# A change to a kernel

A Trainium2 kernel in raw Bass for eight cores. Each change is traced through the code before it is run; then its result is given, and at the end why.

## The inputs

From the reference program:

~~~python
kernel_name = 'mk_hybrid_d1_jaxref_1024_9a2c65'
~~~

The reference program's inputs, by name, type and shape, before any split over the cores:

~~~text
L0_attn_a_x: float32 [16, 2048, 1024]
L0_attn_a_w_q: float32 [1024, 1024]
L0_attn_a_w_k: float32 [1024, 1024]
L0_attn_a_w_v: float32 [1024, 1024]
L0_attn_a_w_o: float32 [1024, 1024]
L0_attn_b_Wqkv: float32 [1024, 3072]
L0_attn_b_bqkv: float32 [3072]
L0_attn_b_Wproj: float32 [1024, 1024]
L0_attn_b_bproj: float32 [1024]
L0_attn_b_gamma: float32 []
L0_ffn_G1_R: float32 [1, 32, 4, 32]
L0_ffn_G2_R: float32 [4, 16, 1, 16]
L0_ffn_G1_I: float32 [1, 32, 4, 32]
L0_ffn_G2_I: float32 [4, 16, 1, 16]
L0_ffn_bias_real: float32 [512]
L0_ffn_bias_imag: float32 [512]
~~~

## The kernel

This version passes the check below. Parts that the changes do not touch are left out, as marked.

~~~python
import contextlib
from math import factorial
import numpy as np
import concourse.bass as bass
import concourse.mybir as mybir
from concourse.bass_utils import run_bass_kernel_spmd
F32 = mybir.dt.float32
BF16 = mybir.dt.bfloat16
AF = mybir.ActivationFunctionType
ALU = mybir.AluOpType
AP = bass.AP
NCORE = 8
SEQ = 2
S = 2048
E = 1024
NT = 16
NPRE = 6
EPS = 1e-5
TWOPI_HI = np.float32(2 * np.pi)
D_HI = np.float32(np.float64(2 * np.pi) - np.float64(TWOPI_HI))
D_LO = np.float32(np.float64(2 * np.pi) - np.float64(TWOPI_HI) - np.float64(D_HI))
PI_HI = np.float32(np.pi)
INV2PI = np.float32(1.0 / np.float64(TWOPI_HI))
TP_A = float(np.float32(np.floor(np.float64(TWOPI_HI) * 512) / 512))
TP_B = float(np.float32(np.float64(TWOPI_HI) - np.float64(TP_A)))
TO_INT = 12582912.0
FREQ = [float(np.float32(np.float64(10000.0) ** (np.float64(i) / 32))) for i in range(32)]
CS = [float(np.float32((-1) ** k / factorial(2 * k + 1))) for k in range(11)]
CC = [float(np.float32((-1) ** k / factorial(2 * k))) for k in range(12)]
CVALS = [0.125, 0.03125, -0.5, -1.0]
ARENA = 210944
O_XT = 0
O_YQ = 32768
O_R3 = 65536
O_QK = O_R3
O_V = O_R3 + 32768
O_P = O_R3 + 57344
O_VB = O_R3
O_MQK = O_R3 + 32768
O_WVP = O_R3 + 49152
O_PT = O_R3 + 32768
O_XT4 = O_R3 + 49152
O_UREP = O_R3 + 53248
O_TQ = O_R3 + 55296
O_R4 = 135168
O_W = O_R4
O_STG = O_R4 + 24576
O_WO = O_R4
O_M = O_R4 + 16384
O_XH2 = O_R4 + 12288
O_STG2 = O_YQ + 24576
O_XS = O_R4 + 28672
O_TAB = 167936
O_XR = 184320
O_XH = 196608
O_TMP = 200704
O_R = 208896
XSLOT1 = [O_XR, O_XR + 4096, O_XR + 8192] + [O_QK + 16384 + i * 4096 for i in range(4)]
XSLOT2 = [O_YQ + i * 4096 for i in range(6)]
XSLOT = [O_XR, O_XR + 4096, O_XR + 8192, O_R3 + 65536]
XSLOTB = [O_XR, O_XR + 4096, O_XR + 8192, O_R3 + 57344, O_R3 + 61440]
class Tally:
    def __init__(self):
        self.n = {}
    def up(self, name, by=1):
        self.n[name] = self.n.get(name, 0) + by
        return self.n[name]
    def at(self, name):
        return self.n.get(name, 0)
SEMS = ("init", "bias", "xl0", "xl1", "xl2", "xl3", "xl4", "xl5", "xl6", "xe0", "xe1", "xe2", "xe3", "xe4", "xe5", "bn", "st1", "sta", "stb", "lg", "veps", "rsl", "rs1", "rsa", "rsb", "nm1", "nma", "nmb",
# ... lines 71 to 76 left out
def build_nc():
    nc = bass.Bass("TRN2", target_bir_lowering=False)
    def din(name, shape, dt=F32):
        return nc.dram_tensor(name, shape, dt, kind="ExternalInput").ap()
# ... lines 81 to 93 left out
    out_t = nc.dram_tensor("out", [SEQ, S, E], F32, kind="ExternalOutput").ap()
    xscr = nc.dram_tensor("xscr", [SEQ, S, E], F32, kind="Internal").ap()
    mscr = nc.dram_tensor("mscr", [128, 4, 1536], BF16, kind="Internal").ap()
    mqkscr = nc.dram_tensor("mqkscr", [128, 8, 1024], BF16, kind="Internal").ap()
    wvpscr = nc.dram_tensor("wvpscr", [128, 8, 1024], BF16, kind="Internal").ap()
    tabscr = nc.dram_tensor("tabscr", [2, 128, 512], F32, kind="Internal").ap()
    bbscr = nc.dram_tensor("bbscr", [1, E], F32, kind="Internal").ap()
    with contextlib.ExitStack() as es:
        def sb(name, shape, dt=F32):
            return es.enter_context(nc.sbuf_tensor(name, shape, dt))
        sem = {k: es.enter_context(nc.semaphore("s_" + k)) for k in SEMS}
# ... lines 105 to 124 left out
        ps = es.enter_context(nc.psum_tensor("ps", [128, 4096], F32))
# ... lines 126 to 128 left out
        def bv(off, n, p0=0, p1=128):
            return ar[p0:p1, off // 2:off // 2 + n]
        def fv(off, n, p0=0, p1=128):
            return ar[p0:p1, off // 2:off // 2 + 2 * n].bitcast(F32)
        def bank(b, n=512, at=0):
            return ps[:, b * 512 + at:b * 512 + at + n]
        def bankb(b):
            return psb[:, b * 1024:(b + 1) * 1024]
        def xt(c, tok, n):
            return bv(O_XT + (c * 2048 + tok) * 2, n)
        def yq(s, c, at=0, n=512):
            return bv(O_YQ + (s * 4096 + c * 512 + at) * 2, n)
        def mat(off, c, at, n):
            return bv(off + (c * 1024 + at) * 2, n)
        tq_ = [fv(O_TMP + i * 2048, 512) for i in range(4)]
        cosg, sing = fv(O_STG, 512), fv(O_STG + 2048, 512)
        twt = fv(O_P + 8192, 512)
        bprow = fv(O_R4 + 28672, 1024, 0, 1)
        bkrep = bv(O_XH + 2048, 1024)
        bvrep = bv(O_R, 1024)
        browf, browb = fv(O_TMP, 1024), fv(O_TMP + 4096, 1024)
        yraw, ysum = fv(O_XH, 512), fv(O_XH + 2048, 512)
        def stag(par, ab, off=O_STG):
            return bv(off + (par * 2 + ab) * 1024, 512)
        def front_stag(q, par, ab):
            return stag(par, ab, O_STG2 if q else O_STG)
        def x_first(q, i):
            return fv(XSLOT2[i % 6] if q else XSLOT1[i % 7], 1024)
        def xh_first(q, i):
            return (O_XH2 if q else O_XH) + i % 2 * 2048
        def sp_program(sy):
            n = Tally()
            stage = [0]
            def fence():
                stage[0] += 1
                for k in ("fPE", "fDVE", "fACT"):
                    sy.wait_ge(sem[k], stage[0])
            def shuffle(q, j):
                r = n.up("ro")
                par = (r - 1) % 2
                g, which, s = j // 8, (1 if j % 8 < 4 else 0), j % 4
                sy.wait_ge(sem["ro"], r)
                for hh in range(4):
                    base = O_QK + (((g % 2) * 2 + hh // 2) * 2 + which) * 4096 + s * 1024
                    for ab in range(1 if j < NPRE else 2):
                        p0 = (hh % 2) * 64 + ab * 32
                        sy.dma_start(out=bv(base, 512, p0, p0 + 32),
                                     in_=(front_stag(q, par, ab) if j < NPRE else stag(par, ab))[32 * hh:32 * hh + 32, :]).then_inc(sem[f"sh{par}"], 16)
            for q in range(SEQ):
                for i in range(0 if q else NT):
                    if i >= 7:
                        sy.wait_ge(sem["nm1"], i - 6)
                    sy.dma_start(out=fv(XSLOT1[i % 7], 1024), in_=x_in[q, i * 128:(i + 1) * 128, :]).then_inc(sem[f"xl{i % 7}"], 16)
                if q == 0:
                    sy.dma_start(out=bcol[:, :], in_=bcol_in[:, :]).then_inc(sem["bias"], 16)
                    sy.dma_start(out=lngc[:, :], in_=AP(gam.tensor, 0, [[0, 128], [1, 1]])).then_inc(sem["bias"], 16)
                    sy.dma_start(out=bprow[:, :], in_=bproj[0:1, :]).then_inc(sem["bprow"], 16)
                    for k, tab in ((1, sing), (0, cosg)):
                        sy.wait_ge(sem["tabg"], 2 - k)
                        sy.dma_start(out=tabscr[k], in_=tab).then_inc(sem["tabs"], 16)
                        sy.wait_ge(sem["tabs"], 16 * (2 - k))
                        for r in range(4):
                            sy.dma_start(out=fv(O_TAB + k * 8192, 2048, r * 32, r * 32 + 32),
                                         in_=AP(tabscr.tensor, k * 65536, [[512, 32], [16384, 4], [1, 512]])).then_inc(sem["tabl"], 16)
                for j in range(NPRE):
                    shuffle(q, j)
                if q == 0:
                    sy.wait_ge(sem["bbv"], 1)
                    sy.dma_start(out=bbscr[0:1, :], in_=bprow[:, :]).then_inc(sem["bbs"], 16)
                    sy.wait_ge(sem["pcv"], 16)
                    sy.dma_start(out=wvpscr[:, :, :], in_=bv(O_QK + 16384, 8192)).then_inc(sem["wvps"], 16)
                    sy.wait_ge(sem["wvps"], 16)
                for j in range(NPRE, 32):
                    shuffle(q, j)
                for par in range(2):
                    sy.wait_ge(sem[f"sh{par}"], 128 * 16 * (q + 1))
                sy.wait_ge(sem["vf"], 32 * (q + 1))
                if q == 0:
# ... lines 207 to 222 left out
                for i in range(NT):
                    sy.wait_ge(sem["pb"], q * 16 + i + 1)
                    sy.dma_start(out=xscr[q, i * 128:(i + 1) * 128, :], in_=fv(XSLOT[i % 4], 1024)).then_inc(sem[f"ss{i % 4}"], 16)
                    if i + 4 < NT:
# ... lines 227 to 244 left out
        def pool_program(g_):
            n = Tally()
            stage = [0]
            def fence():
                stage[0] += 1
                for k in ("fPE", "fDVE", "fACT"):
                    g_.wait_ge(sem[k], stage[0])
            def load_group(g):
                g_.dma_start(out=bv(O_W + (g % 2) * 12288, 6144), in_=wqkv_a[g]).then_inc(sem[f"wg{g % 2}"], 16)
            def load_mat(off, src, name):
                for h in range(4):
                    g_.dma_start(out=bv(off + h * 4096, 2048), in_=src[:, h * 2048:(h + 1) * 2048]).then_inc(sem[name], 16)
            def deviation(ab, slot):
                k, r = ab * 4 + slot * 2, ab * 2 + slot
                a = "ab"[ab]
                g_.wait_ge(sem["st" + a], n.up("st" + a))
                g_.tensor_scalar(out=rstd[:, r:r + 1], in0=mv[:, k + 1:k + 2], scalar1=float(EPS), scalar2=None,
                                 op0=ALU.add).then_inc(sem["veps"], 1)
                g_.wait_ge(sem["veps"], n.up("veps"))
                return g_.tensor_tensor(out=rstd[:, r:r + 1], in0=rstd[:, r:r + 1], in1=cpool[:, 2:3], op=ALU.pow)
            def deviation1(i):
                r = i % 4
                g_.wait_ge(sem["st1"], n.up("st1"))
                g_.tensor_scalar(out=rstd1[:, r:r + 1], in0=mv1[:, 2 * r + 1:2 * r + 2], scalar1=float(EPS), scalar2=None,
                                 op0=ALU.add).then_inc(sem["veps"], 1)
                g_.wait_ge(sem["veps"], n.up("veps"))
                g_.tensor_tensor(out=rstd1[:, r:r + 1], in0=rstd1[:, r:r + 1], in1=cpool[:, 2:3], op=ALU.pow).then_inc(sem["rsl"], 1)
                g_.wait_ge(sem["rsl"], n.up("rsl"))
                g_.tensor_scalar(out=nmr[:, r:r + 1], in0=mv1[:, 2 * r:2 * r + 1], scalar1=-1.0, scalar2=rstd1[:, r:r + 1],
                                 op0=ALU.mult, op1=ALU.mult).then_inc(sem["rs1"], 1)
            def value_ones():
                g_.memset(AP(ar, O_V // 2 + 64, [[ARENA // 2, 128], [192, 64], [1, 64]]), 1.0).then_inc(sem["vones"], 1)
# ... lines 277 to 292 left out
            for q in range(SEQ):
# ... lines 294 to 315 left out
                if q == 0:
                    g_.wait_ge(sem["qm"], NPRE)
                    g_.wait_ge(sem["nm1"], 16)
                    g_.wait_ge(sem["bb"], 1)
# ... lines 320 to 322 left out
                    for kc in range(4):
# ... lines 324 to 326 left out
                        for var in range(2):
                            acc = (real, imag)[var]
                            for c in range(4):
                                par = j % 2
                                a_, b_ = fv(O_XR + par * 4096, 512), fv(O_XR + par * 4096 + 2048, 512)
                                for jj in ((0, 1) if j == 0 else (j + 1,)):
                                    if jj < 32:
# ... lines 334 to 336 left out
                                        g_.dma_start(out=fv(o + 2048, 512), in_=bexp[vv, cc, kk * 128:(kk + 1) * 128, :]).then_inc(sem[f"mld{jj % 2}"], 16)
                                g_.wait_ge(sem[f"mld{par}"], 32 * (j // 2 + 1))
                                j += 1
                                if c == 0:
                                    g_.tensor_tensor(out=acc, in0=a_, in1=b_, op=ALU.mult).then_inc(sem["mm"], 1)
                                    g_.wait_ge(sem["mm"], n.up("mm"))
                                else:
                                    g_.tensor_tensor(out=prod, in0=a_, in1=b_, op=ALU.mult).then_inc(sem["mm"], 1)
                                    g_.wait_ge(sem["mm"], n.up("mm"))
                                    g_.tensor_tensor(out=acc, in0=acc, in1=prod, op=ALU.add).then_inc(sem["mm"], 1)
                                    g_.wait_ge(sem["mm"], n.up("mm"))
                        o1, o2, o3 = bv(O_R, 512), bv(O_R + 1024, 512), bv(O_R4 + 30720, 512)
                        if kc:
                            g_.wait_ge(sem["ms"], 48 * kc)
                        g_.tensor_copy(out=o1, in_=real).then_inc(sem["mo"], 1)
                        g_.tensor_tensor(out=prod, in0=real, in1=imag, op=ALU.add).then_inc(sem["mm"], 1)
                        g_.tensor_tensor(out=o3, in0=imag, in1=real, op=ALU.subtract).then_inc(sem["mo"], 1)
                        g_.wait_ge(sem["mm"], n.up("mm"))
                        g_.tensor_scalar(out=o2, in0=prod, scalar1=-1.0, scalar2=None, op0=ALU.mult).then_inc(sem["mo"], 1)
# ... lines 356 to 371 left out
                for i in range(NT + 2):
                    if i < NT:
                        deviation(0, i % 2).then_inc(sem["rsa"], 1)
                    if i < NT:
                        x_ = fv(XSLOT[i % 4], 1024)
                        g_.wait_ge(sem["nma"], 32 * q + i + 1)
                        g_.tensor_tensor(out=x_, in0=x_, in1=browf, op=ALU.add).then_inc(sem["pa"], 1)
                    if i >= 2:
                        x_ = fv(XSLOT[(i - 2) % 4], 1024)
                        g_.wait_ge(sem["nmb"], 16 * q + i - 1)
                        g_.tensor_tensor(out=x_, in0=x_, in1=browb, op=ALU.add).then_inc(sem["pb"], 1)
                    if 1 <= i <= NT:
                        deviation(1, (i - 1) % 2).then_inc(sem["rsb"], 1)
# ... lines 385 to 388 left out
                for i in range(NT):
# ... lines 390 to 397 left out
                    g_.wait_ge(sem["nma"], 32 * q + 16 + i + 1)
                    g_.tensor_tensor(out=x_, in0=x_, in1=browf, op=ALU.add).then_inc(sem["pa"], 1)
                    for k in ahead[1 if i < 15 else 0:]:
                        deviation1(k)
        def pe_program(t):
            n = Tally()
            stage = [0]
            def fence():
                stage[0] += 1
                t.drain().then_inc(sem["fPE"], 1)
                for k in ("fDVE", "fACT"):
                    t.wait_ge(sem[k], stage[0])
            def leave():
                stage[0] += 1
                t.drain().then_inc(sem["fPE"], 1)
            def mm(out, lhsT, rhs, c, last=7):
                return t.matmul(out, lhsT, rhs, start=(c == 0), stop=(c == last), skip_group_check=True)
            def transposes(b, slot):
                for c in range(8):
                    i = t.transpose(bankb(b)[:, c * 128:(c + 1) * 128], bv(O_XH + slot * 2048 + c * 256, 128), identb[:, :])
                return i
            def values_a(g, tile, b, half):
                for c in range(8):
                    i = mm(bank(b, 256, half * 256), xt(c, tile * 128, 128),
                           bv(O_W + (g % 2) * 12288 + 8192 + c * 512, 256), c)
                return i
            def feed_forward(xa, xsum, b, b1):
                for c in range(4):
                    mm(bank(b + 1), xa(c), bv(O_M + (c * 1536 + 1024) * 2, 512), c, 3)
                    i = mm(bank(b), xa(4 + c), bv(O_M + (c * 1536 + 512) * 2, 512), c, 3)
                i.then_inc(sem["fh"], 1)
                t.wait_ge(sem["xsu"], n.up("xsu"))
                for c in range(4):
                    i = mm(bank(b1), bv(xsum + c * 256, 128), bv(O_M + c * 3072, 512), c, 3)
                i.then_inc(sem["fm"], 1)
            def half_rope(g, j, ab, b, c):
                which, s = (1 if j < 4 else 0), j % 4
                return mm(bank(b), bv(O_W + (g % 2) * 12288 + ((which * 2 + ab) * 1024 + c * 128) * 2, 128),
                          xt(c, s * 512, 512), c)
            def first_transposes(q, i, b):
                t.wait_ge(sem["nm1"], 16 * q + i + 1)
                if q or i >= 2:
                    t.wait_ge(sem["te1"], 16 * q + (i if q else i - 1))
                for c in range(8):
                    m = t.transpose(bankb(b)[:, c * 128:(c + 1) * 128], bv(xh_first(q, i) + c * 256, 128), identb[:, :])
                m.then_inc(sem["tp1"], 1)
            def first_values(q, u):
                if u >= 2:
                    t.wait_ge(sem["va"], 8 * q + u - 1)
                b = (2 if q else 0) + u % 2
                values_a(0, 2 * u, b, 0)
                values_a(0, 2 * u + 1, b, 1).then_inc(sem["vf"], 1)
            def first_rope(q, j):
                k = n.up("qm")
                if j >= 2:
                    t.wait_ge(sem["rpm"], k - 2)
                if q and j == 1:
                    t.wait_ge(sem["xf"], 32 * q)
                for ab in range(2):
                    for c in range(8):
                        i = half_rope(0, j, ab, ((7, 6), (4, 5))[(j + q) % 2][ab], c)
                i.then_inc(sem["qm"], 1)
            def weight_product(l_, r_, u, b):
                j, h = divmod(u, 2)
                for c in range(8):
                    i = mm(bank(b), mat(l_, c, j * 128, 128), mat(r_, c, h * 512, 512), c)
                return i
            t.wait_ge(sem["init"], 2)
            for q in range(SEQ):
                if q == 0:
                    t.wait_ge(sem["wv0"], 16)
                    for i in range(NT):
                        first_transposes(0, i, 4 + i % 2)
                        if i % 2 and i >= 3:
                            t.wait_ge(sem["te1"], i - 1)
                            first_values(0, i // 2 - 1)
                    t.wait_ge(sem["te1"], 16)
                    first_values(0, 7)
                    t.wait_ge(sem["wg0"], 16 * n.up("wg0"))
                    for j in range(NPRE):
                        first_rope(0, j)
                else:
                    t.wait_ge(sem["wg0"], 16 * n.up("wg0"))
                    t.wait_ge(sem["x3"], 16)
# ... lines 482 to 485 left out
                    first_values(1, 1)
                    for j in range(1, NPRE):
                        if j == 3:
                            t.wait_ge(sem["te1"], 32)
# ... lines 490 to 496 left out
                    t.wait_ge(sem["rep"], 1)
                    for h in range(2):
                        for c in range(8):
                            i = mm(bank(h), bvrep[:, c * 128:(c + 1) * 128], mat(O_YQ + 16384, c, h * 512, 512), c)
                    i.then_inc(sem["bb"], 1)
                    for u in range(16):
                        if u % 4 == 0:
                            t.wait_ge(sem[f"pwv{u // 4}"], 16)
                        if u >= 2:
                            t.wait_ge(sem["pcv"], u - 1)
                        weight_product(O_YQ, O_YQ + 16384, u, 2 + u % 2).then_inc(sem["pcm"], 1)
                t.wait_ge(sem["va"], 8 * (q + 1))
                t.wait_ge(sem["te1"], 16 * (q + 1))
                if q == 0:
                    t.wait_ge(sem["bbv"], 1)
                    t.wait_ge(sem["pcv"], 16)
                def scores(it, kt):
                    g, pp, s = it // 8, it % 8 // 4, it % 4
                    k = q * 512 + it * 16 + kt
                    if kt == 0:
                        for par in range(2):
                            cnt = 4 * (4 * q + g) + 2 + ((s + 2 - par) // 2 if pp == 0 else 2)
                            t.wait_ge(sem[f"sh{par}"], 128 * cnt)
                    if k >= 2:
                        t.wait_ge(sem["ex"], k - 1)
                    base = O_QK + ((g % 2) * 2 + pp) * 8192
                    for hh in range(2):
                        i = t.matmul(bank(2 * (k % 2) + hh), bv(base + 4096 + kt * 256, 128, hh * 64, hh * 64 + 64),
                                     bv(base + s * 1024, 512, hh * 64, hh * 64 + 64),
                                     start=True, stop=True, tile_position=(hh * 64, 0), skip_group_check=True)
                    i.then_inc(sem["sm"], 1)
                def row_pair(banks, ops, way, start, stop):
                    for hf in range(2):
                        w = hf ^ way
                        l_, r_ = ops[w]
                        i = t.matmul(banks[w], l_[hf * 64:hf * 64 + 64, :], r_[hf * 64:hf * 64 + 64, :], start=start, stop=stop,
                                     tile_position=(hf * 64, 0), skip_group_check=True)
                    return i
                def values(it, kt, way, second):
                    g, pp = it // 8, it % 8 // 4
                    k = q * 512 + it * 16 + kt
                    if not second:
                        t.wait_ge(sem["ex"], k + 1)
                        if kt == 0:
                            t.wait_ge(sem["yn"], q * 32 + it)
                            if it == 0:
                                t.wait_ge(sem["rpm"], 32 * q + NPRE)
                            if it % 8 == 0:
                                t.wait_ge(sem["vones"], q + 1)
                                t.wait_ge(sem["va"], 8 * (q + 1))
                                if g:
                                    t.wait_ge(sem["vd"], 24 * q + 8 * g)
                    off = O_V + (g % 2) * 12288 + kt * 768 + pp * 384
                    p_ = O_P + (k % 6) * 2048
                    i = row_pair((bank(4), bank(5)), ((bv(off, 128), bv(p_, 512)), (bv(off + 128, 128), bv(p_ + 1024, 512))),
                                 way, kt == 0 and not second, kt == 15 and second)
                    return i
                def fill(it, lo, hi):
                    for k in range(lo, hi):
                        if k < 16 and NPRE + it >= 32 or k >= 16 and it >= 24:
                            return
                        way, c = k // 8 % 2, k % 8
                        if k == 0:
# ... lines 560 to 568 left out
                        if k < 16:
                            g, j = divmod(NPRE + it, 8)
                            which, s = (1 if j < 4 else 0), j % 4
                            w_ = O_W + (g % 2) * 12288 + which * 4096 + c * 256
                            x_ = xt(c, s * 512, 512)
                            i = row_pair((bank(7), bank(6)), ((bv(w_, 128), x_), (bv(w_ + 2048, 128), x_)), way, k == 0, k == 15)
                            if k == 15:
                                i.then_inc(sem["qm"], 1)
                                n.up("qm")
                        else:
                            g, j = it // 8 + 1, it % 8
                            r_ = bv(O_W + (g % 2) * 12288 + 8192 + c * 512, 256)
# ... lines 581 to 632 left out
                for i in range(NT + 3):
# ... lines 634 to 638 left out
                    if i < NT:
                        t.wait_ge(sem["xo"], 16 * q + i) if 16 * q + i else None
                        if n.at("qpm"):
                            t.wait_ge(sem["qe"], n.at("qpm"))
                        if i == 0 or i == 12:
                            t.wait_ge(sem["yt"], 32 * q + (32 if i else 31))
                        for c in range(8):
                            for h in range(2):
# ... lines 647 to 692 left out
                def tail(i, b1):
                    if 1 <= i <= NT:
                        t.wait_ge(sem["nma"], 32 * q + 16 + i)
                        t.wait_ge(sem["tea"], 32 * q + 16 + i - 1)
                        transposes(4, (i - 1) % 2).then_inc(sem["tpa"], 1)
                    if i >= 2:
                        t.wait_ge(sem["tea"], 32 * q + 16 + i - 1)
                        t.wait_ge(sem["xf"], 32 * q + 16 + i - 2)
                        if i % 4 == 3:
                            t.wait_ge(sem["eb"], 64 * q + 16 * min(i // 4 + 2, 4))
                        feed_forward(lambda c: bv(O_XT4 + (i % 2) * 2048 + c * 256, 128), O_XS + (i % 2) * 1024, 6, b1)
                for s in range(4):
# ... lines 705 to 711 left out
                    for kt in range(16):
# ... lines 713 to 717 left out
                        elif k:
                            t.wait_ge(sem["eb"], k - 1 if kt >= 2 else k)
                        for c in range(8):
                            m = mm(bank((u + 1 + kt) % 2), xt(c, kt * 128, 128), yq(s, c), c)
# ... lines 722 to 750 left out
        def dve_program(v):
            n = Tally()
            stage = [0]
            def fence():
                stage[0] += 1
                v.drain().then_inc(sem["fDVE"], 1)
                for k in ("fPE", "fACT"):
                    v.wait_ge(sem[k], stage[0])
            def stats1(q, i):
                if q:
                    v.wait_ge(sem[f"xe{i % 6}"], 16 * n.up(f"xe{i % 6}"))
                else:
                    v.wait_ge(sem[f"xl{i % 7}"], 16 * n.up(f"xl{i % 7}"))
                if i >= 4:
                    v.wait_ge(sem["nm1"], 16 * q + i - 3)
                r = i % 4
                for h in range(2):
                    v.bn_stats(out=bnst1[:, r * 12 + h * 6:r * 12 + h * 6 + 6],
                               in_=x_first(q, i)[:, h * 512:(h + 1) * 512]).then_inc(sem["bn"], 1)
                v.wait_ge(sem["bn"], n.up("bn", 2))
                v.bn_aggr(out=mv1[:, 2 * r:2 * r + 2], in_=bnst1[:, r * 12:r * 12 + 12]).then_inc(sem["st1"], 1)
            def stats(x_, ab, slot):
                for h in range(2):
                    v.bn_stats(out=bnst[:, ab * 24 + slot * 12 + h * 6:ab * 24 + slot * 12 + h * 6 + 6],
                               in_=x_[:, h * 512:(h + 1) * 512]).then_inc(sem["bn"], 1)
                v.wait_ge(sem["bn"], n.up("bn", 2))
                k = ab * 4 + slot * 2
                v.bn_aggr(out=mv[:, k:k + 2], in_=bnst[:, ab * 24 + slot * 12:ab * 24 + slot * 12 + 12]).then_inc(sem["sta" if ab == 0 else "stb"], 1)
            def norm(x_, ab, slot, xh):
                k, r = ab * 4 + slot * 2, ab * 2 + slot
                a = "ab"[ab]
                v.wait_ge(sem["rs" + a], n.up("rs" + a))
                v.tensor_scalar(out=bv(O_XH + xh * 2048, 1024), in0=x_, scalar1=mv[:, k:k + 1], scalar2=rstd[:, r:r + 1],
                                op0=ALU.subtract, op1=ALU.mult).then_inc(sem["nm" + a], 1)
            def sum_parts(out, in0, in1):
                v.tensor_tensor(out=out, in0=in0, in1=in1, op=ALU.add).then_inc(sem["xsu"], 1)
            def add_products(x_, b, b1):
                v.wait_ge(sem["fh"], n.up("fh"))
                v.tensor_tensor(out=x_, in0=ps[:, b * 512:(b + 2) * 512], in1=x_, op=ALU.add).then_inc(sem["xh"], 1)
                v.wait_ge(sem["fm"], n.up("fm"))
                v.wait_ge(sem["xh"], n.up("xh"))
                v.tensor_tensor(out=x_.rearrange("p (h c) -> p h c", h=2), in0=AP(ps, b1 * 512, [[4096, 128], [0, 2], [1, 512]]),
                                in1=x_.rearrange("p (h c) -> p h c", h=2), op=ALU.add).then_inc(sem["xf"], 1)
            def link(inst):
                inst.then_inc(sem["tv"], 1)
                v.wait_ge(sem["tv"], n.up("tv"))
            def tables():
                pos, ang, red, aux = tq_[0], tq_[1], tq_[2], tq_[3]
                v.memset(twt[0:32, 0:32], 0.0).then_inc(sem["tv"], 1)
                v.wait_ge(sem["tv"], n.up("tv"))
# ... lines 801 to 808 left out
                link(v.tensor_scalar(out=ang, in0=pos, scalar1=fcol[:, 0:1], scalar2=None, op0=ALU.mult))
                cnt = pos
                link(v.tensor_scalar(out=aux, in0=ang, scalar1=float(INV2PI) / 2048.0, scalar2=TO_INT, op0=ALU.mult, op1=ALU.add))
                link(v.tensor_scalar(out=aux, in0=aux, scalar1=-TO_INT, scalar2=None, op0=ALU.add))
                link(v.scalar_tensor_tensor(out=red, in0=aux, scalar=-2048.0 * TP_A, in1=ang, op0=ALU.mult, op1=ALU.add))
                link(v.scalar_tensor_tensor(out=red, in0=aux, scalar=-2048.0 * TP_B, in1=red, op0=ALU.mult, op1=ALU.add))
                link(v.tensor_scalar(out=cnt, in0=red, scalar1=float(INV2PI), scalar2=TO_INT, op0=ALU.mult, op1=ALU.add))
                link(v.tensor_scalar(out=cnt, in0=cnt, scalar1=-TO_INT, scalar2=None, op0=ALU.add))
                link(v.scalar_tensor_tensor(out=red, in0=cnt, scalar=-TP_A, in1=red, op0=ALU.mult, op1=ALU.add))
                link(v.scalar_tensor_tensor(out=red, in0=cnt, scalar=-TP_B, in1=red, op0=ALU.mult, op1=ALU.add))
                link(v.scalar_tensor_tensor(out=cnt, in0=aux, scalar=2048.0, in1=cnt, op0=ALU.mult, op1=ALU.add))
                link(v.scalar_tensor_tensor(out=red, in0=cnt, scalar=-float(D_HI), in1=red, op0=ALU.mult, op1=ALU.add))
                link(v.scalar_tensor_tensor(out=red, in0=cnt, scalar=-float(D_LO), in1=red, op0=ALU.mult, op1=ALU.add))
                link(v.tensor_tensor(out=aux, in0=red, in1=red, op=ALU.mult))
                stats1(0, 0)
                stats1(0, 1)
                link(v.tensor_scalar(out=sing, in0=aux, scalar1=CS[10], scalar2=None, op0=ALU.mult))
                for k in range(9, 0, -1):
                    link(v.scalar_tensor_tensor(out=sing, in0=sing, scalar=CS[k], in1=aux, op0=ALU.add, op1=ALU.mult))
                    if k % 2 == 0:
                        stats1(0, 6 - k // 2)
                v.scalar_tensor_tensor(out=sing, in0=sing, scalar=CS[0], in1=red, op0=ALU.add, op1=ALU.mult).then_inc(sem["tabg"], 1)
                link(v.tensor_scalar(out=cosg, in0=aux, scalar1=CC[11], scalar2=None, op0=ALU.mult))
                for k in range(10, 0, -1):
                    link(v.scalar_tensor_tensor(out=cosg, in0=cosg, scalar=CC[k], in1=aux, op0=ALU.add, op1=ALU.mult))
                    if k % 2 == 0:
                        stats1(0, 11 - k // 2)
                v.tensor_scalar_add(out=cosg, in0=cosg, scalar1=CC[0]).then_inc(sem["tabg"], 1)
            def rope(j, pa, pb, stg=O_STG):
                r = n.up("ro") - 1
                par, s = r % 2, j % 4
                cos_ = fv(O_TAB + s * 2048, 512)
                sin_ = fv(O_TAB + 8192 + s * 2048, 512)
                v.wait_ge(sem["qm"], r + 1)
                if r:
                    v.wait_ge(sem["ro"], r)
                v.tensor_tensor(out=tq_[0], in0=bank(pa), in1=cos_, op=ALU.mult)
                v.tensor_tensor(out=tq_[1], in0=bank(pb), in1=sin_, op=ALU.mult)
                v.tensor_tensor(out=tq_[2], in0=bank(pa), in1=sin_, op=ALU.mult)
                v.tensor_tensor(out=tq_[3], in0=bank(pb), in1=cos_, op=ALU.mult).then_inc(sem["rpm"], 1)
                v.wait_ge(sem["rpm"], r + 1)
                if r >= 2:
                    v.wait_ge(sem[f"sh{par}"], 128 * (r // 2))
                v.tensor_tensor(out=stag(par, 0, stg), in0=tq_[0], in1=tq_[1], op=ALU.subtract)
                v.tensor_tensor(out=stag(par, 1, stg), in0=tq_[2], in1=tq_[3], op=ALU.add).then_inc(sem["ro"], 1)
            v.wait_ge(sem["init"], 2)
            for q in range(SEQ):
                if q == 0:
                    tables()
                    for i in range(11, NT):
                        stats1(0, i)
                    v.wait_ge(sem["bias"], 32)
                    link(v.tensor_copy(out=bcolb[:, :], in_=bcol[:, :]))
                    v.tensor_copy(out=bvrep, in_=AP(bcolb, 16, [[24, 128], [1, 8], [0, 128]])).then_inc(sem["rep"], 1)
                    v.wait_ge(sem["tabl"], 16 * 8)
                if q:
                    v.wait_ge(sem["pa"], 32 * q)
                for j in range(NPRE):
                    rope(j, *((7, 6), (4, 5))[(j + q) % 2], O_STG2 if q else O_STG)
                if q == 0:
                    v.wait_ge(sem["bb"], 1)
                    v.wait_ge(sem["bprow"], 16)
                    v.tensor_tensor(out=bprow, in0=ps[0:1, 0:1024], in1=bprow, op=ALU.add).then_inc(sem["bbv"], 1)
                def take(it):
                    v.wait_ge(sem["av"], q * 512 + 16 * (it + 1))
                    if q * 32 + it:
                        v.wait_ge(sem["yt"], q * 32 + it)
                    v.tensor_copy(out=yraw[0:64, :], in_=bank(4)[0:64, :])
                    v.tensor_copy(out=ysum[0:64, :], in_=bank(4)[64:128, :])
                    v.tensor_copy(out=yraw[64:128, :], in_=bank(5)[64:128, :])
                    v.tensor_copy(out=ysum[64:128, :], in_=bank(5)[0:64, :]).then_inc(sem["yn"], 1)
                def scale(it):
                    g, pp, s = it // 8, it % 8 // 4, it % 4
                    v.wait_ge(sem["yn"], q * 32 + it + 1)
                    v.reciprocal(out=ysum, in_=ysum).then_inc(sem["rc"], 1)
                    v.wait_ge(sem["rc"], n.up("rc"))
                    v.tensor_tensor(out=yq(s, 2 * g + pp), in0=yraw, in1=ysum, op=ALU.mult).then_inc(sem["yt"], 1)
                for it in range(32):
                    if it:
                        take(it - 1)
                        scale(it - 1)
                    if NPRE + it < 32:
                        rope(NPRE + it, 7, 6)
                    if it < 24:
                        g, j = it // 8 + 1, it % 8
                        v.wait_ge(sem["vf"], 32 * q + 8 + it + 1)
                        off = O_V // 2 + (g % 2) * 6144 + 2 * j * 384
                        v.tensor_copy(out=AP(ar, off, [[ARENA // 2, 128], [192, 4], [128, 2], [1, 64]]),
                                      in_=AP(ps, 6 * 512, [[4096, 128], [512, 2], [1, 256]])).then_inc(sem["vd"], 1)
                take(31)
                scale(31)
                fence()
                if q == 0:
                    v.tensor_copy(out=bkrep, in_=AP(bcolb, 8, [[24, 128], [1, 8], [0, 128]])).then_inc(sem["rep"], 1)
                    v.wait_ge(sem["colm"], 1)
                    v.tensor_copy(out=qbias[:, :], in_=bank(4, 8, 0))
                    v.tensor_copy(out=ucol[:, :], in_=bank(4, 8, 8))
                    v.tensor_copy(out=c0col[:, :], in_=bank(4, 1, 16)).then_inc(sem["colv"], 1)
                for i in range(NT + 2):
                    xa = fv(XSLOT[i % 4], 1024)
                    if i < NT:
                        v.wait_ge(sem[f"xl{i % 4}"], 16 * n.up(f"xl{i % 4}"))
                        v.wait_ge(sem["om"], 16 * q + i + 1)
                        v.tensor_tensor(out=xa, in0=ps[:, 0:1024], in1=xa, op=ALU.add).then_inc(sem["xo"], 1)
                    if i >= 2:
                        if i >= 3:
# ... lines 915 to 927 left out
                    if 1 <= i <= NT:
                        xb = fv(XSLOT[(i - 1) % 4], 1024)
                        v.wait_ge(sem["pa"], 32 * q + i)
                        add_products(xb, 2, 4)
                        v.wait_ge(sem["xf"], 32 * q + i)
# ... lines 933 to 939 left out
                def sum_b(i):
                    v.wait_ge(sem["tea"], 32 * q + 16 + i + 1)
                    o = O_XT4 + (i % 2) * 2048
                    sum_parts(bv(O_XS + (i % 2) * 1024, 512), bv(o, 512), bv(o + 1024, 512))
                def add_ffn(i):
                    x_ = fv(XSLOTB[i % 5], 1024)
                    v.wait_ge(sem["pa"], 32 * q + 16 + i + 1)
                    add_products(x_, 6, (q * 68 + min((i + 3) // 4, 3) * 17) % 2)
                more = q + 1 < SEQ
                for s in range(4):
                    if more and s == 3:
                        for k in range(4):
                            stats1(q + 1, k)
                    for d in range(4):
# ... lines 954 to 959 left out
                        v.wait_ge(sem["sb"], q * 64 + s * 16 + kt + 1)
                        v.tensor_tensor(out=blk, in0=blk, in1=t_, op=ALU.add).then_inc(sem["mk1"], 1)
                        v.wait_ge(sem["mk1"], n.up("mk1"))
                        v.tensor_tensor(out=blk, in0=blk, in1=dmat[:, :], op=ALU.mult).then_inc(sem["mk1"], 1)
                        v.wait_ge(sem["mk1"], n.up("mk1"))
                        v.tensor_tensor(out=blk, in0=blk, in1=t_, op=ALU.subtract).then_inc(sem["mk"], 1)
                    if s:
                        add_ffn(4 * s - 3)
                    for qt in range(4):
# ... lines 969 to 976 left out
                        v.scalar_tensor_tensor(out=x_, in0=ps[:, 1024:2048], scalar=recb[:, i % 2:i % 2 + 1], in1=x_,
                                               op0=ALU.mult, op1=ALU.add).then_inc(sem["x3"], 1)
                        v.wait_ge(sem["x3"], 16 * q + i + 1)
                        stats(x_, 0, i % 2)
# ... lines 981 to 985 left out
                        norm(x_, 0, i % 2, i % 2)
                        if qt < 3 and i >= 2:
                            add_ffn(i - 2)
                        for k in ahead[1:]:
# ... lines 990 to 999 left out
        def act_program(c):
            n = Tally()
            stage = [0]
            def fence():
                stage[0] += 1
                c.drain().then_inc(sem["fACT"], 1)
                for k in ("fPE", "fDVE"):
                    c.wait_ge(sem[k], stage[0])
            def leave():
                stage[0] += 1
                c.drain().then_inc(sem["fACT"], 1)
                c.wait_ge(sem["fPE"], stage[0])
            def turn(ab, b, tile):
                a = "ab"[ab]
                c.wait_ge(sem["tp" + a], n.up("tp" + a))
                c.activation(out=AP(ar, O_XT // 2 + tile * 128, [[ARENA // 2, 128], [2048, 8], [1, 128]]), in_=bankb(b),
                             func=AF.Copy).then_inc(sem["te" + a], 1)
            def values_out(q, u):
                c.wait_ge(sem["vf"], 32 * q + u + 1)
                c.activation(out=AP(ar, O_V // 2 + 2 * u * 384, [[ARENA // 2, 128], [192, 4], [128, 2], [1, 64]]),
                             in_=bank((2 if q else 0) + u % 2), func=AF.Copy).then_inc(sem["va"], 1)
            def first_norm(q, i):
                r = i % 4
                c.wait_ge(sem["rs1"], 16 * q + i + 1)
                if i >= 2:
                    c.wait_ge(sem["tp1"], 16 * q + i - 1)
                c.activation(out=bv(xh_first(q, i), 1024), in_=x_first(q, i), func=AF.Identity,
                             scale=rstd1[:, r:r + 1], bias=nmr[:, r:r + 1]).then_inc(sem["nm1"], 1)
            def first_load(i):
                c.dma_start(out=x_first(1, i), in_=x_in[1, i * 128:(i + 1) * 128, :]).then_inc(sem[f"xe{i % 6}"], 16)
            def first_turn(q, i, b):
                c.wait_ge(sem["tp1"], 16 * q + i + 1)
                c.activation(out=AP(ar, O_XT // 2 + i * 128, [[ARENA // 2, 128], [2048, 8], [1, 128]]), in_=bankb(b),
                             func=AF.Copy).then_inc(sem["te1"], 1)
            def next_norm(i):
                first_norm(1, i)
                if i + 6 < NT:
                    c.wait_ge(sem["nm1"], 16 + i + 1)
                    first_load(i + 6)
            def rows_out(q, j):
                r = 32 * q + j + 1
                par, which, s = (r - 1) % 2, (1 if j < 4 else 0), j % 4
                c.wait_ge(sem["ro"], r)
                for hh in range(4):
                    p0 = (hh % 2) * 64 + 32
                    c.dma_start(out=bv(O_QK + ((hh // 2) * 2 + which) * 4096 + s * 1024, 512, p0, p0 + 32),
                                in_=front_stag(q, par, 1)[32 * hh:32 * hh + 32, :]).then_inc(sem[f"sh{par}"], 16)
            c.wait_ge(sem["init"], 2)
            for q in range(SEQ):
                if q == 0:
                    for i in range(NT + 1):
                        if i < NT:
                            first_norm(0, i)
                        if i >= 1:
                            first_turn(0, i - 1, 4 + (i - 1) % 2)
                        if i >= 4 and i % 2 == 0:
                            values_out(0, i // 2 - 2)
                    values_out(0, 7)
                    for j in range(NPRE):
                        rows_out(0, j)
                else:
                    first_turn(1, 14, 0)
                    values_out(1, 0)
                    first_turn(1, 15, 0)
                    values_out(1, 1)
                    rows_out(1, 0)
                    for j in range(1, NPRE):
                        for u in ((2,), (3,), (4,), (5, 6), (7,))[j - 1]:
                            values_out(1, u)
                        rows_out(1, j)
                    for k in (3, 4):
                        c.wait_ge(sem[f"os{k}"], 16 * 3)
                if q == 0:
                    c.wait_ge(sem["bias"], 32)
                    c.activation(out=lngc[:, :], in_=lngc[:, :], func=AF.Ln).then_inc(sem["lg"], 1)
                    c.wait_ge(sem["lg"], n.up("lg"))
                    c.wait_ge(sem["dec"], 1)
                    c.activation(out=dmat[:, :], in_=dmat[:, :], func=AF.Exp, scale=lngc[:, 0:1]).then_inc(sem["dece"], 1)
                    for u in range(16):
                        j, h = divmod(u, 2)
                        c.wait_ge(sem["pcm"], u + 1)
                        c.activation(out=bv(O_QK + 16384 + j * 2048 + h * 1024, 512), in_=bank(2 + u % 2),
                                     func=AF.Copy).then_inc(sem["pcv"], 1)
                for k in range(q * 512, (q + 1) * 512):
                    c.wait_ge(sem["sm"], k + 1)
                    if k >= 6:
                        c.wait_ge(sem["av"], k - 5)
                    b = 2 * (k % 2)
                    c.activation(out=bv(O_P + (k % 6) * 2048, 1024), in_=ps[:, b * 512:(b + 2) * 512], func=AF.Exp,
                                 scale=0.125).then_inc(sem["ex"], 1)
                leave()
                if q == 0:
                    for u in range(16):
                        c.wait_ge(sem["pcm"], 16 + u + 1)
                        c.activation(out=mat(O_MQK, u // 2, (u % 2) * 512, 512), in_=bank(u % 4), func=AF.Copy).then_inc(sem["pcv"], 1)
                for i in range(NT + 3):
                    if i >= 3:
                        turn(1, 5, i - 3)
                    if 1 <= i <= NT:
                        turn(0, 4, i - 1)
                    if i >= 3:
                        c.wait_ge(sem["vm"], n.up("vm"))
                        c.activation(out=mat(O_VB, i - 3, 0, 1024), in_=ps[:, 3072:4096], func=AF.Copy).then_inc(sem["ve"], 1)
                        if (i - 3) % 4 == 3:
                            if i == 6 and q == 0:
                                c.wait_ge(sem["colv"], 1)
                            for oc in range(8):
# ... lines 1107 to 1112 left out
                def turn_b(i):
                    c.wait_ge(sem["tpa"], n.up("tpa"))
                    c.activation(out=bv(O_XT4 + (i % 2) * 2048, 1024), in_=bankb(4), func=AF.Copy).then_inc(sem["tea"], 1)
                more = q + 1 < SEQ
                for s in range(4):
# ... lines 1118 to 1120 left out
                    for kt in range(16):
# ... lines 1122 to 1125 left out
                        c.activation(out=bv(O_PT + kt * 1024, 512), in_=bank((u + 1 + kt) % 2), func=AF.Exp,
                                     scale=0.03125).then_inc(sem["eb"], 1)
                        if more and s == 3 and kt in (9, 11):
                            next_norm(kt // 11)
                    if more and s == 2:
                        for k in range(6):
                            first_load(k)
                    if s:
                        turn_b(4 * s - 2)
                    for qt in range(4):
                        i = 4 * s + qt
                        if more and s == 3:
                            for k in range(3 * qt, 3 * qt + 3):
                                first_turn(1, k, 0)
# ... lines 1140 to 1159 left out
_NC_CACHE = {}
def _get_nc():
    if "nc" not in _NC_CACHE:
        _NC_CACHE["nc"] = build_nc()
    return _NC_CACHE["nc"]
# ... lines 1165 to 1172 left out
    def expand(G1, G2):
        t1 = np.transpose(G1[0], (1, 2, 0))
        Ae = np.broadcast_to(t1[:, :, None, :, None],
                             (4, 32, 16, 32, 16)).reshape(4, 512, 512)
        t2 = np.transpose(G2[:, :, 0, :], (0, 2, 1))
        Be = np.broadcast_to(t2[:, None, :, None, :],
                             (4, 32, 16, 32, 16)).reshape(4, 512, 512)
        return np.ascontiguousarray(Ae), np.ascontiguousarray(Be)
    AeR, BeR = expand(G1R, G2R)
    AeI, BeI = expand(G1I, G2I)
    def tiles(w):
        return np.ascontiguousarray(np.transpose(w.reshape(8, 128, -1), (1, 0, 2)).reshape(128, -1))
    def split(w, g):
        r = w.reshape(16, 32, 2, E)[4 * g:4 * g + 4]
        return [tiles(np.transpose(r[:, :, k, :].reshape(128, E))) for k in range(2)]
# ... lines 1188 to 1215 left out
~~~

## The check

Each version is built for the chip and then run in the instruction-level simulator with its race detector on. The run must end, and the outputs must be finite and agree with the reference within bounds. A version can fail by a data race, a semaphore race, a deadlock, NaN or inf, wrong values, a read of memory that it has not written, or a refusal by the build. The simulator fills memory that was never written with NaN and refuses most reads of bytes that still belong to an earlier tile. The race detector takes semaphore waits and drains, with what follows from them, as order. Queue order serves between TensorE's matmuls and transposes, except in the row-tile case below; on another engine it does not order a compute instruction's write after an earlier compute instruction's read, whatever the distance. It also counts as data races, when nothing orders them, two engines on one PSUM bank and 32-partition quadrant, reads included; two matmuls from different row tiles of one tiling mode into one bank and quadrant; and two Pool instructions in which different Q7 cores both read or both write the same 16 partitions, the cores being counted from each operand's start partition. A wait on an engine's compute instruction covers its earlier compute instructions. Most reads of SBUF or PSUM bytes last written under another tensor's name are refused, padding included.

## Change 1, to the kernel above

~~~diff
--- before.py
+++ after.py
@@ -150,8 +150,8 @@
         yraw, ysum = fv(O_XH, 512), fv(O_XH + 2048, 512)
         def stag(par, ab, off=O_STG):
             return bv(off + (par * 2 + ab) * 1024, 512)
-        def front_stag(q, par, ab):
-            return stag(par, ab, O_STG2 if q else O_STG)
+        def front_stag(q, j, ab):
+            return bv((O_STG2 + j % 4 * 2048 if q else O_P + j * 2048) + ab * 1024, 512)
         def x_first(q, i):
             return fv(XSLOT2[i % 6] if q else XSLOT1[i % 7], 1024)
         def xh_first(q, i):
@@ -173,7 +173,7 @@
                     for ab in range(1 if j < NPRE else 2):
                         p0 = (hh % 2) * 64 + ab * 32
                         sy.dma_start(out=bv(base, 512, p0, p0 + 32),
-                                     in_=(front_stag(q, par, ab) if j < NPRE else stag(par, ab))[32 * hh:32 * hh + 32, :]).then_inc(sem[f"sh{par}"], 16)
+                                     in_=(front_stag(q, j, ab) if j < NPRE else stag(par, ab))[32 * hh:32 * hh + 32, :]).then_inc(sem[f"sh{par}"], 16)
             for q in range(SEQ):
                 for i in range(0 if q else NT):
                     if i >= 7:
@@ -515,7 +515,7 @@
                     k = q * 512 + it * 16 + kt
                     if kt == 0:
                         for par in range(2):
-                            cnt = 4 * (4 * q + g) + 2 + ((s + 2 - par) // 2 if pp == 0 else 2)
+                            cnt = 4 * (4 * q + g) + 2 + ((max(s, 1 - g) + 2 - par) // 2 if pp == 0 else 2)
                             t.wait_ge(sem[f"sh{par}"], 128 * cnt)
                     if k >= 2:
                         t.wait_ge(sem["ex"], k - 1)
@@ -834,9 +834,10 @@
                     if k % 2 == 0:
                         stats1(0, 11 - k // 2)
                 v.tensor_scalar_add(out=cosg, in0=cosg, scalar1=CC[0]).then_inc(sem["tabg"], 1)
-            def rope(j, pa, pb, stg=O_STG):
+            def rope(q, j, pa, pb):
                 r = n.up("ro") - 1
                 par, s = r % 2, j % 4
+                out = [front_stag(q, j, ab) if j < NPRE else stag(par, ab) for ab in range(2)]
                 cos_ = fv(O_TAB + s * 2048, 512)
                 sin_ = fv(O_TAB + 8192 + s * 2048, 512)
                 v.wait_ge(sem["qm"], r + 1)
@@ -847,10 +848,10 @@
                 v.tensor_tensor(out=tq_[2], in0=bank(pa), in1=sin_, op=ALU.mult)
                 v.tensor_tensor(out=tq_[3], in0=bank(pb), in1=cos_, op=ALU.mult).then_inc(sem["rpm"], 1)
                 v.wait_ge(sem["rpm"], r + 1)
-                if r >= 2:
+                if j >= (4 if q else NPRE):
                     v.wait_ge(sem[f"sh{par}"], 128 * (r // 2))
-                v.tensor_tensor(out=stag(par, 0, stg), in0=tq_[0], in1=tq_[1], op=ALU.subtract)
-                v.tensor_tensor(out=stag(par, 1, stg), in0=tq_[2], in1=tq_[3], op=ALU.add).then_inc(sem["ro"], 1)
+                v.tensor_tensor(out=out[0], in0=tq_[0], in1=tq_[1], op=ALU.subtract)
+                v.tensor_tensor(out=out[1], in0=tq_[2], in1=tq_[3], op=ALU.add).then_inc(sem["ro"], 1)
             v.wait_ge(sem["init"], 2)
             for q in range(SEQ):
                 if q == 0:
@@ -864,7 +865,7 @@
                 if q:
                     v.wait_ge(sem["pa"], 32 * q)
                 for j in range(NPRE):
-                    rope(j, *((7, 6), (4, 5))[(j + q) % 2], O_STG2 if q else O_STG)
+                    rope(q, j, *((7, 6), (4, 5))[(j + q) % 2])
                 if q == 0:
                     v.wait_ge(sem["bb"], 1)
                     v.wait_ge(sem["bprow"], 16)
@@ -888,7 +889,7 @@
                         take(it - 1)
                         scale(it - 1)
                     if NPRE + it < 32:
-                        rope(NPRE + it, 7, 6)
+                        rope(q, NPRE + it, 7, 6)
                     if it < 24:
                         g, j = it // 8 + 1, it % 8
                         v.wait_ge(sem["vf"], 32 * q + 8 + it + 1)
@@ -1043,7 +1044,7 @@
                 for hh in range(4):
                     p0 = (hh % 2) * 64 + 32
                     c.dma_start(out=bv(O_QK + ((hh // 2) * 2 + which) * 4096 + s * 1024, 512, p0, p0 + 32),
-                                in_=front_stag(q, par, 1)[32 * hh:32 * hh + 32, :]).then_inc(sem[f"sh{par}"], 16)
+                                in_=front_stag(q, j, 1)[32 * hh:32 * hh + 32, :]).then_inc(sem[f"sh{par}"], 16)
             c.wait_ge(sem["init"], 2)
             for q in range(SEQ):
                 if q == 0:
@@ -1080,6 +1081,9 @@
                         c.wait_ge(sem["pcm"], u + 1)
                         c.activation(out=bv(O_QK + 16384 + j * 2048 + h * 1024, 512), in_=bank(2 + u % 2),
                                      func=AF.Copy).then_inc(sem["pcv"], 1)
+                if q == 0:
+                    for par in range(2):
+                        c.wait_ge(sem[f"sh{par}"], 128 * (NPRE // 2))
                 for k in range(q * 512, (q + 1) * 512):
                     c.wait_ge(sem["sm"], k + 1)
                     if k >= 6:
~~~

### Trace

**Step 1. The hunks.**
- `front_stag(q, j, ab)`: for q=0, six slots at `O_P + j*2048`; for q=1, four slots at `O_STG2 + j%4*2048`. It was two slots in O_STG or O_STG2.
- SP `shuffle`: source address by j instead of par. Semaphores sh0/sh1 are unchanged.
- PE `scores`: `max(s, 1 - g)` in the sh0/sh1 count at kt=0.
- DVE `rope(q, j, pa, pb)`: new `out` list. The sh wait now runs only when `j >= (4 if q else NPRE)`. Both callers are altered.
- ACT `rows_out`: source by j.
- ACT before the exp loop at q=0: two waits, sh0 and sh1 >= 128*3 = 384.

**Step 2. Addresses at q=0.** O_R3=65536, so O_P=122880. Slots j=0..5 cover 122880 to 135168, and O_R4=135168, so the last slot ends where O_W begins. Below lies O_V: 98304 plus two groups of 12288 bytes ends at 122880. Each slot is 2 by 1024 bytes, that is two tiles of 512 bf16. The range equals the six exp slots `O_P + (k % 6) * 2048`. XSLOT1 covers 184320 to 196608 and 81920 to 98304, so there is no overlap with the early loads. O_XT, O_YQ and O_QK lie below O_V.

**Step 3. Does `twt` collide?** `twt = fv(O_P + 8192, 512)` is 131072 to 133120, exactly slot j=4. Its printed use is the DVE memset on `twt[0:32, 0:32]`; lines 801 to 808 are left out. Queue order alone would not order a DVE write after an earlier read. However, a long chain of `link(...)` follows in `tables`, each waiting on tv, and a wait on a later DVE instruction covers the earlier ones. Rope j=4 comes after `tables()`, so the DVE side is ordered.

**Step 4. Front staging against exp at q=0.** Exp k=0..5 overwrites slots 0..5, which the shuffle DMAs read. ACT waits for both sh semaphores at 384. Each j makes 4 DMAs on SP (ab=0) and 4 on ACT (ab=1), 8*16=128. par 0 carries j=0,2,4 and par 1 carries j=1,3,5, so 384 is the full sum on each.

Could a later shuffle fill that count while a front DMA is outstanding? Shuffle j=6 needs ro 7. Rope r=6 has j=6 >= 6 and waits sh0 >= 128*3 first; r=7 waits sh1 >= 384 likewise. So the first 384 on each semaphore can only be the front DMAs. The Trainium skill's DMA page warns that several DMAs in flight on one semaphore make partial counts meaningless; here only the full sum is awaited.

**Step 5. Does any wait still ask for a partial sum?** Ropes 0..5 at q=0 are no longer serialised, so sh0=128 or 256 would be ambiguous. Scores:
- it=0, q=0, g=0, s=0: max(0,1)=1; par 0 gives 2+3//2=3, par 1 gives 2+2//2=3. Both 384.
- s=1: 3 and 3. s=2: par 0 2+4//2=4, par 1 2+3//2=3; j=6 is the fourth on par 0. s=3: 4 and 4.
- g=1: max(s,0)=s; s=0 gives 7 and 6. Ropes j=8..11 give six on each parity and j=12 the seventh on par 0.
- Last of q=0, g=3, pp=1: 12+4=16, 2048.

The old par 1 count at s=0 was 2, which would have been partial; the new expression removes it. From r=6 on, each parity is again serialised by the rope wait `128 * (r // 2)`.

**Step 6. q=1 counts.** r=32+j. Ropes j=0..3 do not wait. j=4: r=36, sh0 >= 128*18, the 16 old ones plus j=0 and j=2. j=5: r=37, sh1 >= 128*18, plus j=1 and j=3. j=6: r=38, 19. The shuffle of j=4 cannot start before the wait at 18 because ro 37 follows it. Slots 0 and 1 are reused by j=4 and j=5, and their reads by SP and ACT are both inside those counts. Scores it=0 asks 16+2+1=19 on both parities, the full front sum.

Could q=1 increments disturb q=0 waits at 2048? SP waits both at 128*16 before leaving that phase. PE's last wait precedes its fence with DVE. Rope 32 is far later: DVE has consumed x loads and then `pa` at 32 in between.

**Step 7. Wider STG2 at q=1.** O_STG2=32768+24576=57344, four slots to 65536, where O_QK begins. The new half, 61440 to 65536, is yq(3, 4..7). XSLOT2 ends at 57344, so the prefetched x is clear. Who last reads yq(3, c)? PE, in `yq(s, c)` for s=3. Does DVE's write follow it? Rope waits `qm` at r+1, and that increment belongs to a PE matmul placed after those score matmuls; matmuls complete in program order. The old writes of yq(3) by ACT precede those reads.

Next writer: `scale(3)` writes yq(3,0) over slot 0, and it=31 reaches slot 3. `scale(3)` runs at it=4, after rope 6 and rope 7 waited sh0 and sh1 at 19, covering all six front shuffles. Ordered.

**Step 8. O_STG after the move.** At q=0 its first rope writer is j=6, stag(0). The earlier contents are `cosg` and `sing`, read by DMA to tabscr. DVE waits `tabl` at 128, which follows the SP wait on tabs. At q=1, j=6 used O_STG before too, and still waits 19.

**Step 9. Other hazards in rope.** The tq_ tiles keep their wait on ro (r) before being overwritten, and rpm before the two output operations. The shared operands stay in SBUF bf16 with all 128 partitions, legal on VectorE. Slots 0..5 at q=0 are each written once before exp. Both stag halves are written before ro, so the DMA reads only fresh bytes.

**Step 10. Deadlock?** ACT's new waits need SP's front shuffles, issued before SP waits bbv and pcv, and its own rows_out, already issued. Neither needs an exp. PE's larger par 1 count needs j=5, also in the front. Removed DVE waits only loosen the order. At q=1, rope 4 needs rows_out(1,0) and (1,2). The latter sits behind values_out u=2,3, which PE produces without rope 4.

**Step 11. Left out code.** Parts of `pool_program`, `fill`, `sp_program` and `tables` are unseen. A scratch use of O_P or of 61440 to 65536 there cannot be excluded. Pool's `real`, `imag` and `prod` are live beside exp, which writes O_P.

**Step 12. Weighing.** No printed line shows a fault. The riskiest new access is exp writing slots that shuffle DMAs read at q=0, closed by ACT's waits `128 * (NPRE // 2)`. Next is the partial count in scores, closed by `max(s, 1 - g)`. The forecast is a pass, with a data race in unseen scratch as the residual risk.

Verdict before the run: it passes the check (chance of passing: 86 in 100).

### Result

The version passed the check.

## Why change 1 passed

A near version failed with a semaphore race:

~~~text
SemaphoreRace: DVE (I-24495) waits for semaphore $165 s_sh0 >= 2176, which can be met by SP (I-503) (incremented it to 2064), Activation (I-28179) (incremented it to 2080), SP (I-504) (incremented it to 2096), Activation (I-28180) (incremented it to 2112), SP (I-505) (incremented it to 2128), Activation (I-28181) (incremented it to 2144), SP (I-506) (incremented it to 2160), Activation (I-28182) (incremented it to 2176) and also by SP (I-513) (incremented it to 2192), Activation (I-28193) (incremented it to 2208), SP (I-514) (incremented it to 2224), Activation (I-28194) (incremented it to 2240), SP (I-515) (incremented it to 2256), Activation (I-28195) (incremented it to 2272), SP (I-516) ( [cut]
~~~

From that version to this one:

~~~diff
--- before.py
+++ after.py
@@ -516,5 +516,5 @@
                     if kt == 0:
                         for par in range(2):
-                            cnt = 4 * (4 * q + g) + 2 + ((s + 2 - par) // 2 if pp == 0 else 2)
+                            cnt = 4 * (4 * q + g) + 2 + ((max(s, 1 - g) + 2 - par) // 2 if pp == 0 else 2)
                             t.wait_ge(sem[f"sh{par}"], 128 * cnt)
                     if k >= 2:
@@ -849,7 +849,5 @@
                 v.tensor_tensor(out=tq_[3], in0=bank(pb), in1=cos_, op=ALU.mult).then_inc(sem["rpm"], 1)
                 v.wait_ge(sem["rpm"], r + 1)
-                if q and 4 <= j < NPRE:
-                    v.wait_ge(sem[f"sh{par}"], 128 * (r // 2 - 1))
-                elif j >= NPRE + 2:
+                if j >= (4 if q else NPRE):
                     v.wait_ge(sem[f"sh{par}"], 128 * (r // 2))
                 v.tensor_tensor(out=out[0], in0=tq_[0], in1=tq_[1], op=ALU.subtract)
~~~

Likeliest break: sh0 and sh1 now count several front shuffles in flight together. At q=1, ropes j=0 to 3 run with no sh wait, so j=0 and j=2 both add to sh0 above its 2048.

The near version waited `128 * (r // 2 - 1)` for j=4. There r=36, giving 2176, the sum j=0 alone should bring. Its message lists that wait as met by increments 2064 to 2176 and also by 2192 onward. The message does not name the j, but at q=1 only even j add to sh0, so the group after j=0's 128 is j=2's shuffle.

The passing line, `if j >= (4 if q else NPRE)` with `128 * (r // 2)`, asks 2304: all of j=0 and j=2. j=4's shuffle cannot add before `ro` reaches 37, after that wait. At q=0 the first rope wait is r=6 at 384, so j=6 cannot fill ACT's new wait of 384.

The other differing line is the scores count. Its old value at q=0, s=0, par 1 was 256; `max(s, 1 - g)` makes it 384. The part of the message shown names only the DVE wait at q=1; the near version held the old count too, but no message about it is shown.

The deciding rule comes from the message: one wait must not be reachable by different increments, unless those it did not count are ordered after the wait or after the increments it counted. The Trainium skill's DMA page agrees that a shared semaphore can fill early.

On a chip. No chip run of this version is shown, and a pass in the simulator leaves that open.

The trace in hindsight. Steps 4 to 6 decided it, and their sums recount: 384 at q=0, 2304 for j=4 and j=5 at q=1, 2432 at scores it=0.

Step 9 is false at "The shared operands stay in SBUF bf16": `tq_` and the tables come from `fv`, so they are F32; only the staging outputs are bf16. Its "each written once before exp" holds for the ropes only, since step 3's `twt` is also written in slot 4.

Step 3 rested partly on the left-out lines of `tables`. Step 7's `qm` order and "old writes of yq(3) by ACT", and step 10's values order, rested partly on left-out lines. Step 11's "live beside exp" is not shown, since lines of that Pool block, with the addresses, are left out.

The pass settles, for the simulator, the doubt about unseen scratch in O_P and 61440 to 65536.

To carry over. When more staging slots let several DMAs share one semaphore in flight, check that every wait asks for the full sum of those that may be outstanding, except DMAs whose increments are ordered after that wait or after the increments it counts.
